# A change to a kernel

A Trainium2 kernel in raw Bass. Each change is traced through the code before it is run; then its result is given, and at the end why.

## The inputs

From the reference program:

~~~python
kernel_name = 'mk_seq_preln_d1_jaxref_r8_2db59b'
_drawn_inputs = setup_inputs
def setup_inputs(seed: int=0):
    np.random.seed(seed)
    _w = jnp.asarray
    def _L0_attn_setup():
        import jax, jax.numpy as jnp
        import numpy as np
        EMBED_DIM = 128
        key = jax.random.key(seed)
        ks = jax.random.split(key, 9)
        B, S, D = (4, 512, EMBED_DIM)
        s = 1.0 / np.sqrt(D)
        inp = {'x': jax.random.normal(ks[0], (B, S, D), dtype=jnp.float32)}
        names = ['q', 'k', 'v', 'out']
        for i, n in enumerate(names):
            inp[f'w_{n}'] = jax.random.uniform(ks[1 + 2 * i], (D, D), jnp.float32, -s, s)
            inp[f'b_{n}'] = jax.random.uniform(ks[2 + 2 * i], (D,), jnp.float32, -s, s)
        return inp
    _L0_attn_in = _L0_attn_setup()
    def _L0_ffn_setup():
        import jax, jax.numpy as jnp
        import numpy as np
        B, S, H, I, E = (2, 512, 128, 64, 8)
        key = jax.random.key(seed)
        ks = jax.random.split(key, 5)
        scale_h = 1.0 / np.sqrt(H)
        scale_i = 1.0 / np.sqrt(I)
        return {'hidden_states': jax.random.normal(ks[0], (B, S, H), dtype=jnp.float32), 'gate_w': jax.random.normal(ks[1], (E, H), dtype=jnp.float32) * scale_h, 'w_gate': jax.random.normal(ks[2], (E, I, H), dtype=jnp.float32) * scale_h, 'w_up': jax.random.normal(ks[3], (E, I, H), dtype=jnp.float32) * scale_h, 'w_down': jax.random.normal(ks[4], (E, H, I), dtype=jnp.float32) * scale_i}
    _L0_ffn_in = _L0_ffn_setup()
    _d = {'L0_attn_x': _L0_attn_in['x'], 'L0_attn_w_q': _L0_attn_in['w_q'], 'L0_attn_b_q': _L0_attn_in['b_q'], 'L0_attn_w_k': _L0_attn_in['w_k'], 'L0_attn_b_k': _L0_attn_in['b_k'], 'L0_attn_w_v': _L0_attn_in['w_v'], 'L0_attn_b_v': _L0_attn_in['b_v'], 'L0_attn_w_out': _L0_attn_in['w_out'], 'L0_attn_b_out': _L0_attn_in['b_out'], 'L0_ffn_gate_w': _L0_ffn_in['gate_w'], 'L0_ffn_w_gate': _L0_ffn_in['w_gate'], 'L0_ffn_w_up': _L0_ffn_in['w_up'], 'L0_ffn_w_down': _L0_ffn_in['w_down']}
    _x0 = _d['L0_attn_x']
    _d['L0_attn_x'] = jax.random.normal(jax.random.fold_in(jax.random.key(seed), 1), (8, 256, 128), dtype=_x0.dtype)
    del _x0
    return _d
def setup_inputs(seed=0):
    import zlib
    import numpy as np
    out = dict(_drawn_inputs(seed))
    spreads = {}
    factors = {'L0_attn_b_q': 4.869, 'L0_attn_b_k': 8.0}
    for name, (base, spread) in spreads.items():
        noise = np.random.default_rng([zlib.crc32(name.encode()), seed]).standard_normal(out[name].shape)
        drawn = base * np.exp(spread * noise) if base else spread * noise
        out[name] = jnp.asarray(drawn.astype(out[name].dtype))
    for name, factor in factors.items():
        out[name] = (out[name] * factor).astype(out[name].dtype)
    return out
~~~

## The kernel

This version passes the check below. Parts that the changes do not touch are left out, as marked.

~~~python
from contextlib import ExitStack
import concourse.bass as bass
from concourse import mybir
F32 = mybir.dt.float32
F32R = mybir.dt.float32r
BF16 = mybir.dt.bfloat16
ALU = mybir.AluOpType
ACT = mybir.ActivationFunctionType
AX_X = mybir.AxisListType.X
P = 128
D = 128
BATCHES, SEQ = 8, 256
EXPERTS, HIDDEN = 8, 64
BT = SEQ // P
TILES = BATCHES * BT
CHUNKS = EXPERTS * HIDDEN // P
PER_CHUNK = P // HIDDEN
SCALE = float(D) ** -0.5
EPS = 1e-5
PENALTY = -1e30
LOOPED = 3
AHEAD = 2 * BT
PAIRS = (BATCHES - LOOPED) // 2
WQ, WK, WV, WOT, BQ, BK, BV = 0, D, 2 * D, 3 * D, 4 * D, 4 * D + 1, 4 * D + 2
ATTN_COLS = 4 * D + 3
def layer_kernel(nc, x, attn_w, bo, gate_up_t, down_t, router_t, out):
    with ExitStack() as ctx:
        def sb(name, shape, dt=F32):
            return ctx.enter_context(nc.sbuf_tensor(name, shape, dt))
        def bank(name):
            return ctx.enter_context(nc.psum_tensor(name, [P, 512], F32))
        def sem(name):
            return ctx.enter_context(nc.semaphore(name))
        x_all = sb("x_all", [P, TILES, D])
        x_bias = sb("x_bias", [P, TILES, D])
        x_mid = sb("x_mid", [P, TILES, D])
        y_all = sb("y_all", [P, TILES, D])
        attn_sb = sb("attn_sb", [P, ATTN_COLS])
        bo_row = sb("bo_row", [1, D])
# ... lines 40 to 42 left out
        down_w = sb("down_w", [P, CHUNKS, D])
        router_w = sb("router_w", [P, EXPERTS])
        ident = sb("ident", [P, P])
        ones = sb("ones", [P, P])
        bv_wide = sb("bv_wide", [P, P])
        bq_wide = sb("bq_wide", [P, P])
# ... lines 49 to 56 left out
        out_bias = sb("out_bias", [P, D])
        qk_bias = sb("qk_bias", [P, 1])
# ... lines 59 to 93 left out
        hid_t = sb("hid_t", [P, 2, CHUNKS, SEQ])
        tanh_g = sb("tanh_g", [P, 2, SEQ])
        silu2 = sb("silu2", [P, 2, SEQ])
        turn_bank = bank("turn_bank")
# ... lines 98 to 100 left out
        attn_bank = bank("attn_bank")
        even_bank, odd_bank = bank("gate_up_even"), bank("gate_up_odd")
        down_bank = bank("down_bank")
        loop_banks = (even_bank, odd_bank, attn_bank, even_bank)
        wide_banks = (even_bank, odd_bank, score_bank, probs_bank)
        x_first_in, x_rest_in = sem("x_first_in"), sem("x_rest_in")
        attn_in, bo_in, gate_up_in, down_in, router_in = (
            sem("attn_in"), sem("bo_in"), sem("gate_up_in"), sem("down_in"), sem("router_in"))
        out_stored = sem("out_stored")
        filled, wide_set = sem("filled"), sem("wide_set")
        ident_set, penalty_set, prefer_set = sem("ident_set"), sem("penalty_set"), sem("prefer_set")
        m_multiplied, vo_w_multiplied, bias_multiplied = (
            sem("m_multiplied"), sem("vo_w_multiplied"), sem("bias_multiplied"))
        m_ready, vo_w_ready, bias_ready = sem("m_ready"), sem("vo_w_ready"), sem("bias_ready")
        split_hi, split_ready = sem("split_hi"), sem("split_ready")
        stats1_done, mv1_done, var1_done, rstd1_done, shift1_done = (
            sem("stats1_done"), sem("mv1_done"), sem("var1_done"), sem("rstd1_done"), sem("shift1_done"))
# ... lines 118 to 125 left out
        stats2_done, mv2_done, var2_done, rstd2_done, xm_done = (
            sem("stats2_done"), sem("mv2_done"), sem("var2_done"), sem("rstd2_done"), sem("xm_done"))
# ... lines 128 to 134 left out
        xs_done, xs_turned, xs_hi_ready, xs_lo_ready = (
            sem("xs_done"), sem("xs_turned"), sem("xs_hi_ready"), sem("xs_lo_ready"))
        gate_up_done, tanh_done, silu_done, hid_done = (
            sem("gate_up_done"), sem("tanh_done"), sem("silu_done"), sem("hid_done"))
        down_done, y_done = sem("down_done"), sem("y_done")
        x_dram = x.rearrange("b (h p) d -> p (b h) d", p=P)
        out_dram = out.rearrange("b (h p) d -> p (b h) d", p=P)
        def batch_tiles(buffer, b):
            return buffer[:, bass.ds(b * BT, BT), :]
        def tile_of(buffer, b, t):
            return buffer[:, bass.ds(b * BT + t, 1), :].rearrange("p a d -> p (a d)")
        def cols(t, width=P):
            return slice(t * width, (t + 1) * width)
        block = ctx.enter_context(nc.Block())
        @block.sync
        def _(sp):
            sp.dma_start(x_all[:, 0:AHEAD, :], x_dram[:, 0:AHEAD, :]).then_inc(x_first_in, 16)
            sp.dma_start(x_all[:, AHEAD:TILES, :], x_dram[:, AHEAD:TILES, :]).then_inc(x_rest_in, 16)
            sp.dma_start(down_w[:, :, :], down_t.rearrange("(c p) d -> p c d", p=P)).then_inc(down_in, 16)
            with sp.Fori(0, BATCHES) as h:
                sp.wait_ge(y_done, h + 1)
                sp.dma_start(batch_tiles(out_dram, h), batch_tiles(y_all, h)).then_inc(out_stored, 16)
            sp.wait_ge(out_stored, 16 * BATCHES)
        @block.gpsimd
        def _(pool):
            nc.gpsimd.memset(ident[:, :], 0.0).then_inc(ident_set, 1)
            pool.wait_ge(ident_set, 1)
            nc.gpsimd.affine_select(out=ident[:, :], in_=ident[:, :], compare_op=ALU.not_equal, fill=1.0,
                                    base=0, pattern=[[-1, P]], channel_multiplier=1).then_inc(ident_set, 1)
            def inverse_std1(lo, hi, step):
                pool.wait_ge(mv1_done, hi)
                nc.gpsimd.tensor_tensor(rstd1[:, lo:hi], mv1[:, lo:hi, 1], eps[:, lo:hi], ALU.add
                                        ).then_inc(var1_done, 1)
                pool.wait_ge(var1_done, step)
                nc.gpsimd.tensor_tensor(rstd1[:, lo:hi], rstd1[:, lo:hi], half_neg[:, lo:hi], ALU.pow
                                        ).then_inc(rstd1_done, 1)
            def inverse_std2(j, p):
                pool.wait_ge(mv2_done, j + 1)
                nc.gpsimd.tensor_tensor(var2[:, p, :], mv2[:, p, :, 1], eps[:, 0:BT], ALU.add
                                        ).then_inc(var2_done, 1)
                pool.wait_ge(var2_done, j + 1)
                nc.gpsimd.tensor_tensor(rstd2[:, p, :], var2[:, p, :], half_neg[:, 0:BT], ALU.pow
                                        ).then_inc(rstd2_done, 1)
            def normalise2(j, p):
                def spread(v):
                    return v.rearrange("p (t a) -> p t a", a=1).broadcast_to([P, BT, D])
                nc.gpsimd.tensor_tensor(centred[:, p, :, :], batch_tiles(x_mid, j), spread(mv2[:, p, :, 0]),
                                        ALU.subtract).then_inc(centred_done, 1)
                pool.wait_ge(centred_done, j + 1)
                nc.gpsimd.tensor_tensor(xm[:, p, :, :], centred[:, p, :, :], spread(rstd2[:, p, :]),
                                        ALU.mult).then_inc(xm_done, 1)
            def add_bias(i):
                bias = out_bias[:, :].rearrange("p (a d) -> p a d", a=1).broadcast_to([P, BT, D])
                nc.gpsimd.tensor_tensor(batch_tiles(x_bias, i), batch_tiles(x_all, i), bias, ALU.add
                                        ).then_inc(x_bias_ready, 1)
            pool.wait_ge(filled, 3)
            inverse_std1(0, AHEAD, 1)
            nc.gpsimd.memset(penalty[:, :, :, :], 0.0).then_inc(penalty_set, 1)
            pool.wait_ge(penalty_set, 1)
            nc.gpsimd.affine_select(out=penalty[:, :, :, :], in_=penalty[:, :, :, :], compare_op=ALU.not_equal,
                                    fill=PENALTY, base=0,
                                    pattern=[[-PER_CHUNK, CHUNKS], [-1, PER_CHUNK], [0, HIDDEN]],
                                    channel_multiplier=1).then_inc(penalty_set, 1)
            nc.gpsimd.iota(prefer[:, :, :], pattern=[[0, BT], [-1, EXPERTS]], base=EXPERTS,
                           channel_multiplier=0, allow_small_or_imprecise_dtypes=True).then_inc(prefer_set, 1)
            inverse_std1(AHEAD, LOOPED * BT, 2)
            inverse_std1(LOOPED * BT, TILES, 3)
            pool.wait_ge(x_rest_in, 16)
            pool.wait_ge(split_hi, 1)
            nc.gpsimd.tensor_tensor(gate_up_lo[:, :, :, :], gate_up[:, :, :, :],
                                    gate_up_hi[:, :, :, :].bitcast(F32), ALU.subtract).then_inc(split_ready, 1)
            pool.wait_ge(bias_ready, 1)
            for b in range(LOOPED):
                add_bias(b)
            for b in range(LOOPED):
# ... lines 210 to 220 left out
        def _(act):
            act.dma_start(attn_sb[:, :], attn_w).then_inc(attn_in, 16)
            act.dma_start(bo_row[:, :], bo).then_inc(bo_in, 16)
            act.dma_start(gate_up[:, :, :, :], gate_up_t.rearrange("d (a c p) -> d a c p", a=2, p=P)
                          ).then_inc(gate_up_in, 16)
            act.dma_start(router_w[:, :], router_t).then_inc(router_in, 16)
            nc.scalar.preload_act_table(ACT.Exp)
            def keep_vo_product():
                product = odd_bank
                act.wait_ge(vo_w_multiplied, 1)
                nc.scalar.activation(vo_sb[:, 0:D], product[:, 0:D], ACT.Copy)
                nc.scalar.activation(vo_sb[:, D:D + 1], product[:, D:D + 1], ACT.Copy, scale=SCALE
                                     ).then_inc(vo_w_ready, 1)
            def keep_biases():
                products = even_bank
                act.wait_ge(bias_multiplied, 1)
                nc.scalar.activation(qk_bias[:, :], products[:, D:D + 1], ACT.Copy, scale=SCALE)
                nc.scalar.activation(out_bias[:, :], products[:, 0:D], ACT.Copy).then_inc(bias_ready, 1)
            def normalise1(i, p):
                for t in range(BT):
                    tile = bass.ds(i * BT + t, 1)
                    last = nc.scalar.activation(xn[:, p, t, :], tile_of(x_all, i, t), ACT.Identity,
                                                scale=rstd1[:, tile], bias=shift1[:, tile])
                last.then_inc(xn_done, 1)
            def keep_xn(i, p, source=turn_bank):
                act.wait_ge(xn_turned, i + 1)
                nc.scalar.activation(xn_t[:, p, :], source[:, 0:SEQ], ACT.Copy).then_inc(xn_t_ready, 1)
            def keep_q(i, p, source=query_bank):
                act.wait_ge(q_multiplied, i + 1)
                nc.scalar.activation(q_t[:, p, :], source[:, 0:SEQ], ACT.Identity, scale=SCALE,
                                     bias=q_bias[:, 0:1]).then_inc(q_ready, 1)
            def keep_vo(i, p, source=probs_bank):
                act.wait_ge(vo_multiplied, i + 1)
                nc.scalar.activation(vo[:, p, :, :],
                                     source[:, 0:BT * (D + 1)].rearrange("p (t n) -> p t n", t=BT),
                                     ACT.Copy).then_inc(vo_ready, 1)
            def exponents(i, p, source=score_bank, tiles=range(BT)):
                act.wait_ge(bias_done, i + 1)
                for t in tiles:
                    last = nc.scalar.activation(probs[:, p, t, :], source[:, cols(t, SEQ)], ACT.Exp,
                                                bias=exp_bias[:, p, t:t + 1], accum_out=row_sum[:, p, t:t + 1])
                if t == BT - 1:
                    last.then_inc(exp_done, 1)
            def keep_probs(i, p, source=probs_bank):
                act.wait_ge(probs_turned, i + 1)
                nc.scalar.activation(probs_t[:, p, :, :], source[:, :].rearrange("p (j i) -> p j i", j=BT),
                                     ACT.Copy).then_inc(probs_t_ready, 1)
            def keep_xm(j, p):
                act.wait_ge(xm_turned, j + 1)
                nc.scalar.activation(xm_t[:, p, :], turn_bank[:, 0:SEQ], ACT.Copy).then_inc(xm_t_ready, 1)
            def exp_of_top(j, p):
                act.wait_ge(top_done, j + 1)
                nc.scalar.activation(exp_top[:, p, :], top[:, p, :], ACT.Exp, scale=-1.0).then_inc(top_exp_done, 1)
            def weigh_xm(j, p):
                act.wait_ge(route_w_done, j + 1)
                for t in range(BT):
                    last = nc.scalar.activation(xs[:, p, t, :], xm[:, p, t, :], ACT.Copy,
                                                scale=route_w[:, p, t:t + 1])
                last.then_inc(xs_done, 1)
            def keep_unrouted(j, p):
                act.wait_ge(unrouted_turned, j + 1)
                nc.scalar.activation(unrouted_t[:, p, :], query_bank[0:EXPERTS, 0:SEQ], ACT.Copy
                                     ).then_inc(unrouted_t_ready, 1)
            def round_xs(j, p):
                act.wait_ge(xs_turned, j + 1)
                nc.scalar.activation(xs_hi[:, p, :], turn_bank[:, 0:SEQ], ACT.Copy).then_inc(xs_hi_ready, 1)
            def tanh_of_gate(h, c, banks=loop_banks):
                act.wait_ge(gate_up_done, CHUNKS * h + c + 1)
                if c >= 2 or banks is wide_banks:
                    act.wait_ge(silu_done, CHUNKS * h + c - 1)
                nc.scalar.activation(tanh_g[:, c % 2, :], banks[c][:, 0:SEQ], ACT.Tanh, scale=0.5
                                     ).then_inc(tanh_done, 1)
            def round_weights():
                act.wait_ge(gate_up_in, 16)
                nc.scalar.activation(gate_up_hi[:, :, :, :], gate_up[:, :, :, :], ACT.Copy).then_inc(split_hi, 1)
            keep_vo_product()
            keep_xn(0, 0)
            keep_xn(1, 1, attn_bank)
            keep_q(0, 0)
            keep_vo(0, 0)
            round_weights()
            keep_biases()
            keep_q(1, 1, turn_bank)
            exponents(0, 0)
            keep_vo(1, 1, attn_bank)
            keep_xn(2, 0, even_bank)
            keep_probs(0, 0)
            keep_q(2, 0, odd_bank)
# ... lines 309 to 314 left out
            exp_of_top(0, 0)
            act.wait_ge(shift1_done, 1)
            act.wait_ge(xn_done, 3)
            normalise1(3, 1)
            weigh_xm(0, 0)
            keep_unrouted(0, 0)
            round_xs(0, 0)
            def one_pass(i, j, h, a, p):
                keep_xn(i, a, query_bank)
                keep_xm(j, a)
                tanh_of_gate(h, 0)
                keep_q(i, a)
                exp_of_top(j, a)
                keep_vo(i, a)
                tanh_of_gate(h, 1)
                exponents(i, a, tiles=[0])
                tanh_of_gate(h, 2)
                exponents(i, a, tiles=[1])
                tanh_of_gate(h, 3)
                weigh_xm(j, a)
                keep_probs(i, a)
                keep_unrouted(j, a)
                round_xs(j, a)
# ... lines 338 to 340 left out
                             1 - p, p)
                    normalise1(pair * 2 + (LOOPED + p + 1), p)
            one_pass(7, 5, 4, 1, 0)
            tanh_of_gate(5, 0, wide_banks)
            for j, h in ((6, 5), (7, 6)):
                keep_xm(j, j % 2)
                tanh_of_gate(h, 1, wide_banks)
                exp_of_top(j, j % 2)
                tanh_of_gate(h, 2, wide_banks)
                weigh_xm(j, j % 2)
                keep_unrouted(j, j % 2)
                tanh_of_gate(h, 3, wide_banks)
                round_xs(j, j % 2)
                tanh_of_gate(h + 1, 0, wide_banks)
            for c in range(1, CHUNKS):
                tanh_of_gate(7, c, wide_banks)
        @block.vector
        def _(dve):
            nc.vector.memset(eps[:, :], EPS).then_inc(filled, 1)
            nc.vector.memset(half_neg[:, :], -0.5).then_inc(filled, 1)
            nc.vector.memset(ones[:, :], 1.0).then_inc(filled, 1)
            def statistics1(lo, hi):
                for t in range(lo, hi):
                    nc.vector.bn_stats(stats1[:, t, :], x_all[:, t, :]).then_inc(stats1_done, 1)
                for t in range(lo, hi):
                    dve.wait_ge(stats1_done, t + 1)
                    nc.vector.bn_aggr(mv1[:, t, :], stats1[:, t, :]).then_inc(mv1_done, 1)
            def mean_shift(lo, hi):
                dve.wait_ge(rstd1_done, 3)
                nc.vector.scalar_tensor_tensor(out=shift1[:, lo:hi], in0=mv1[:, lo:hi, 0], scalar=-1.0,
                                               in1=rstd1[:, lo:hi], op0=ALU.mult, op1=ALU.mult
                                               ).then_inc(shift1_done, 1)
            def row_shift(i, p):
                dve.wait_ge(vo_ready, i + 1)
                nc.vector.tensor_scalar(shift[:, p, :], vo[:, p, :, D], qk_bias[:, 0:1], None, ALU.add
                                        ).then_inc(shift_done, 1)
            def row_maxima(i, p, source=score_bank):
                dve.wait_ge(scored, i + 1)
                nc.vector.tensor_reduce(neg_max[:, p, :], source[:, :].rearrange("p (t j) -> p t j", t=BT),
                                        AX_X, ALU.max, negate=True).then_inc(max_done, 1)
            def less_shift(i, p):
                dve.wait_ge(shift_done, i + 1)
                dve.wait_ge(max_done, i + 1)
                nc.vector.tensor_tensor(neg_max_less[:, p, :], neg_max[:, p, :], shift[:, p, :], ALU.subtract
                                        ).then_inc(less_done, 1)
            def exponent_bias(i, p):
                dve.wait_ge(less_done, i + 1)
                nc.vector.tensor_tensor(exp_bias[:, p, :], neg_max_less[:, p, :], shift[:, p, :], ALU.add
                                        ).then_inc(bias_done, 1)
            def row_inverse(i, p):
                dve.wait_ge(exp_done, i + 1)
                nc.vector.reciprocal(row_inv[:, p, :], row_sum[:, p, :]).then_inc(row_inv_done, 1)
            def add_attention(i, p, source=attn_bank):
                dve.wait_ge(x_bias_ready, i + 1)
                dve.wait_ge(row_inv_done, i + 1)
# ... lines 396 to 403 left out
            def statistics2(j, p):
                dve.wait_ge(x_mid_done, j + 1)
                carry_wait()
                for t in range(BT):
                    last = nc.vector.bn_stats(stats2[:, p, t, :], tile_of(x_mid, j, t))
                last.then_inc(stats2_done, 1)
            def moments2(j, p):
                dve.wait_ge(stats2_done, j + 1)
                carry_wait()
                for t in range(BT):
                    last = nc.vector.bn_aggr(mv2[:, p, t, :], stats2[:, p, t, :])
                last.then_inc(mv2_done, 1)
            def normalise1(i, p):
                for t in range(BT):
                    last = nc.vector.tensor_scalar(xn[:, p, t, :], x_all[:, i * BT + t, :],
                                                   mv1[:, i * BT + t, 0:1], rstd1[:, i * BT + t:i * BT + t + 1],
                                                   ALU.subtract, ALU.mult)
                last.then_inc(xn_done, 1)
            def choose_expert(j, p, source=query_bank):
                logits = source[:, 0:BT * EXPERTS].rearrange("p (t e) -> p t e", t=BT)
                def spread(v):
                    return v[:, p, :].rearrange("p (t a) -> p t a", a=1).broadcast_to([P, BT, EXPERTS])
                dve.wait_ge(logits_done, j + 1)
                nc.vector.tensor_reduce(top[:, p, :], logits, AX_X, ALU.max).then_inc(top_done, 1)
                dve.wait_ge(top_done, j + 1)
                nc.vector.tensor_tensor(is_top[:, p, :, :], logits, spread(top), ALU.is_equal
                                        ).then_inc(is_top_done, 1)
                dve.wait_ge(is_top_done, j + 1)
                nc.vector.tensor_tensor(ranked[:, p, :, :], is_top[:, p, :, :], prefer[:, :, :], ALU.mult
                                        ).then_inc(ranked_done, 1)
                dve.wait_ge(ranked_done, j + 1)
                nc.vector.tensor_reduce(first[:, p, :], ranked[:, p, :, :], AX_X, ALU.max).then_inc(first_done, 1)
                dve.wait_ge(first_done, j + 1)
                nc.vector.tensor_tensor(unrouted[:, p, :, :], ranked[:, p, :, :], spread(first), ALU.not_equal
                                        ).then_inc(unrouted_done, 1)
            def one_and_exp_of_top(j, p):
                dve.wait_ge(top_exp_done, j + 1)
                nc.vector.tensor_scalar(exp_top1[:, p, :], exp_top[:, p, :], 1.0, None, ALU.add
                                        ).then_inc(exp_top1_done, 1)
            def weight_of_expert(j, p):
                dve.wait_ge(exp_top1_done, j + 1)
                nc.vector.reciprocal(route_w[:, p, :], exp_top1[:, p, :]).then_inc(route_w_done, 1)
            def rest_of_xs(j, p):
                dve.wait_ge(xs_hi_ready, j + 1)
                nc.vector.tensor_tensor(xs_lo[:, p, :], turn_bank[:, 0:SEQ], xs_hi[:, p, :].bitcast(F32),
                                        ALU.subtract).then_inc(xs_lo_ready, 1)
            def hidden(h, p, c, banks=loop_banks):
                gate_up_bank = banks[c]
                dve.wait_ge(tanh_done, CHUNKS * h + c + 1)
                nc.vector.scalar_tensor_tensor(out=silu2[:, c % 2, :], in0=tanh_g[:, c % 2, :], scalar=1.0,
                                               in1=gate_up_bank[:, 0:SEQ], op0=ALU.add, op1=ALU.mult
                                               ).then_inc(silu_done, 1)
                dve.wait_ge(silu_done, CHUNKS * h + c + 1)
                nc.vector.scalar_tensor_tensor(out=hid_t[:, p, c, :], in0=gate_up_bank[:, SEQ:2 * SEQ], scalar=0.5,
                                               in1=silu2[:, c % 2, :], op0=ALU.mult, op1=ALU.mult
                                               ).then_inc(hid_done, 1)
            def add_experts(h):
                dve.wait_ge(down_done, h + 1)
                nc.vector.tensor_tensor(batch_tiles(y_all, h),
                                        down_bank[:, 0:BT * D].rearrange("p (t d) -> p t d", t=BT),
                                        batch_tiles(x_mid, h), ALU.add).then_inc(y_done, 1)
            def keep_m():
                dve.wait_ge(m_multiplied, 1)
                nc.vector.tensor_copy(m_sb[:, :], even_bank[:, 0:D]).then_inc(m_ready, 1)
                nc.vector.tensor_scalar(q_bias[:, :], even_bank[:, D:D + 1], SCALE, None, ALU.mult
                                        ).then_inc(m_ready, 1)
            dve.wait_ge(x_first_in, 16)
            statistics1(0, AHEAD)
            dve.wait_ge(attn_in, 16)
            nc.vector.tensor_copy(bv_wide[:, :], attn_sb[:, BV:BV + 1].broadcast_to([P, P])).then_inc(wide_set, 1)
            nc.vector.tensor_copy(bq_wide[:, :], attn_sb[:, BQ:BQ + 1].broadcast_to([P, P])).then_inc(wide_set, 1)
            keep_m()
            dve.wait_ge(rstd1_done, 1)
            normalise1(0, 0)
            normalise1(1, 1)
            dve.wait_ge(x_rest_in, 16)
            statistics1(AHEAD, LOOPED * BT)
            statistics1(LOOPED * BT, LOOPED * BT + 4)
            statistics1(LOOPED * BT + 4, TILES)
            row_maxima(0, 0)
            dve.wait_ge(bias_ready, 1)
            row_shift(0, 0)
            less_shift(0, 0)
            exponent_bias(0, 0)
            dve.wait_ge(rstd1_done, 2)
            normalise1(2, 0)
            row_maxima(1, 1, down_bank)
            row_shift(1, 1)
# ... lines 492 to 515 left out
            def one_pass(i, j, h, a, p):
                hidden(h, p, 0)
                choose_expert(j, a, attn_bank)
                row_maxima(i, a)
                row_shift(i, a)
                one_and_exp_of_top(j, a)
                less_shift(i, a)
                weight_of_expert(j, a)
                exponent_bias(i, a)
                hidden(h, p, 1)
                hidden(h, p, 2)
                hidden(h, p, 3)
                row_inverse(i, a)
                rest_of_xs(j, a)
# ... lines 530 to 537 left out
            one_pass(7, 5, 4, 1, 0)
            add_attention(7, 1)
            add_experts(4)
            hidden(5, 1, 0, wide_banks)
            statistics2(7, 1)
            moments2(7, 1)
            for j, h in ((6, 5), (7, 6)):
                choose_expert(j, j % 2)
                one_and_exp_of_top(j, j % 2)
                weight_of_expert(j, j % 2)
                hidden(h, h % 2, 1, wide_banks)
                hidden(h, h % 2, 2, wide_banks)
                rest_of_xs(j, j % 2)
                hidden(h, h % 2, 3, wide_banks)
                hidden(h + 1, 1 - h % 2, 0, wide_banks)
                add_experts(h)
            for c in range(1, CHUNKS):
                hidden(7, 1, c, wide_banks)
            add_experts(7)
        @block.tensor
        def _(pe):
            wq, wk, wv, wo_t = (attn_sb[:, w:w + D] for w in (WQ, WK, WV, WOT))
            def m_product():
                pe.wait_ge(attn_in, 16)
                nc.tensor.matmul(even_bank[:, 0:D], wq, wk, start=True, stop=True)
                nc.tensor.matmul(even_bank[:, D:D + 1], wk, attn_sb[:, BQ:BQ + 1], start=True, stop=True
                                 ).then_inc(m_multiplied, 1)
            def vo_product():
                nc.tensor.matmul(odd_bank[:, 0:D], wv, wo_t, start=True, stop=True)
                nc.tensor.matmul(odd_bank[:, D:D + 1], wq, attn_sb[:, BK:BK + 1], start=True, stop=True
                                 ).then_inc(vo_w_multiplied, 1)
            def bias_products():
                biases = even_bank
                pe.wait_ge(m_ready, 2)
                pe.wait_ge(wide_set, 2)
                nc.tensor.matmul(biases[:, D:D + 1], bq_wide[:, :], attn_sb[:, BK:BK + 1], start=True, stop=True)
                pe.wait_ge(filled, 3)
                pe.wait_ge(bo_in, 16)
                nc.tensor.matmul(biases[:, 0:D], bv_wide[:, :], wo_t, start=True, stop=False)
                nc.tensor.matmul(biases[:, 0:D], ones[0:1, :], bo_row[:, :], start=False, stop=True
                                 ).then_inc(bias_multiplied, 1)
            def turn(source, p, done, target=turn_bank):
                for t in range(BT):
                    last = nc.tensor.transpose(target[:, cols(t)], source[:, p, t, :], ident[:, :])
                last.then_inc(done, 1)
            def turn_xn(i, p, target=turn_bank):
                pe.wait_ge(xn_done, i + 1)
                turn(xn, p, xn_turned, target)
            def query(i, p, target=query_bank):
                pe.wait_ge(xn_t_ready, i + 1)
                nc.tensor.matmul(target[:, 0:SEQ], m_sb[:, :], xn_t[:, p, :], start=True, stop=True
                                 ).then_inc(q_multiplied, 1)
            def value(i, p, target=probs_bank):
                pe.wait_ge(xn_t_ready, i + 1)
                for t in range(BT):
                    last = nc.tensor.matmul(target[:, cols(t, D + 1)], xn_t[:, p, cols(t)], vo_sb[:, :],
                                            start=True, stop=True)
                last.then_inc(vo_multiplied, 1)
            def scores(i, p, target=score_bank):
                pe.wait_ge(q_ready, i + 1)
                for t in range(BT):
                    last = nc.tensor.matmul(target[:, cols(t, SEQ)], q_t[:, p, cols(t)], xn_t[:, p, :],
                                            start=True, stop=True)
                last.then_inc(scored, 1)
            def turn_probs(i, p, target=probs_bank):
                pe.wait_ge(vo_ready, i + 1)
                pe.wait_ge(exp_done, i + 1)
# ... lines 605 to 616 left out
            def turn_xm(j, p):
                pe.wait_ge(xm_done, j + 1)
                turn(xm, p, xm_turned)
            def logits(j, p, target=query_bank):
                pe.wait_ge(xm_t_ready, j + 1)
                for t in range(BT):
                    last = nc.tensor.matmul(target[:, cols(t, EXPERTS)], xm_t[:, p, cols(t)],
                                            router_w[:, :], start=True, stop=True)
                last.then_inc(logits_done, 1)
            def turn_unrouted(j, p):
                pe.wait_ge(unrouted_done, j + 1)
                for t in range(BT):
                    last = nc.tensor.transpose(query_bank[0:EXPERTS, cols(t)], unrouted[:, p, t, :], ident[:, :])
                last.then_inc(unrouted_turned, 1)
            def turn_xs(j, p):
                pe.wait_ge(xs_done, j + 1)
                turn(xs, p, xs_turned)
            def gate_and_up(h, p, c, banks=loop_banks):
                target = banks[c]
                if c == 0:
                    pe.wait_ge(xs_lo_ready, h + 1)
                    pe.wait_ge(unrouted_t_ready, h + 1)
                if banks is wide_banks:
                    pe.wait_ge(hid_done, max(CHUNKS * 5, CHUNKS * h + c + 1 - CHUNKS))
                elif banks[c] in banks[:c]:
                    pe.wait_ge(hid_done, CHUNKS * h + banks.index(banks[c]) + 1)
                for which in range(2):
                    half = target[:, cols(which, SEQ)]
                    w_hi, w_lo = gate_up_hi[:, which, c, :], gate_up_lo[:, which, c, :]
                    if which == 0:
                        nc.tensor.matmul(half, penalty[:, c, :, :].rearrange("e s i -> e (s i)"),
                                         unrouted_t[:, p, :], start=True, stop=False)
                    nc.tensor.matmul(half, w_lo, xs_hi[:, p, :], start=(which == 1), stop=False)
                    nc.tensor.matmul(half, w_hi, xs_lo[:, p, :], start=False, stop=False)
                    last = nc.tensor.matmul(half, w_hi, xs_hi[:, p, :], start=False, stop=True)
                last.then_inc(gate_up_done, 1)
            def down(h, p, t, chunks):
                pe.wait_ge(hid_done, CHUNKS * h + chunks[-1] + 1)
                for c in chunks:
                    last = nc.tensor.matmul(down_bank[:, cols(t)], hid_t[:, p, c, cols(t)], down_w[:, c, :],
                                            start=(c == 0), stop=(c == CHUNKS - 1))
                if t == BT - 1 and c == CHUNKS - 1:
                    last.then_inc(down_done, 1)
            every = list(range(CHUNKS))
            m_product()
            vo_product()
            pe.wait_ge(ident_set, 2)
            turn_xn(0, 0)
            turn_xn(1, 1, attn_bank)
            query(0, 0)
            pe.wait_ge(vo_w_ready, 1)
            value(0, 0)
            scores(0, 0)
            bias_products()
            query(1, 1, turn_bank)
            value(1, 1, attn_bank)
            scores(1, 1, down_bank)
            pe.wait_ge(bias_ready, 1)
            turn_xn(2, 0, even_bank)
            turn_probs(0, 0)
            query(2, 0, odd_bank)
            value(2, 0, turn_bank)
            attend(0, 0)
            scores(2, 0, even_bank)
# ... lines 681 to 693 left out
            def one_pass(i, j, h, a, p):
                pe.wait_ge(unrouted_t_ready, h + 1)
                turn_xn(i, a, query_bank)
                pe.wait_ge(xs_lo_ready, h + 1)
                turn_xm(j, a)
                gate_and_up(h, p, 0)
                query(i, a)
                pe.wait_ge(x_mid_done, i)
                logits(j, a, attn_bank)
                value(i, a)
                scores(i, a)
                gate_and_up(h, p, 1)
                pe.wait_ge(is_top_done, j + 1)
                gate_and_up(h, p, 2)
                gate_and_up(h, p, 3)
                turn_unrouted(j, a)
                down(h, p, 0, [0, 1])
                turn_probs(i, a)
                down(h, p, 0, [2])
                turn_xs(j, a)
                down(h, p, 0, [3])
                attend(i, a)
                down(h, p, 1, every)
            with pe.Fori(0, PAIRS) as pair:
                for p in range(2):
                    one_pass(pair * 2 + (LOOPED + p), pair * 2 + (LOOPED + p - 2), pair * 2 + (LOOPED + p - 3),
                             1 - p, p)
            one_pass(7, 5, 4, 1, 0)
            gate_and_up(5, 1, 0, wide_banks)
            for j, h in ((6, 5), (7, 6)):
                turn_xm(j, j % 2)
                gate_and_up(h, h % 2, 1, wide_banks)
                logits(j, j % 2)
                gate_and_up(h, h % 2, 2, wide_banks)
                gate_and_up(h, h % 2, 3, wide_banks)
                turn_unrouted(j, j % 2)
                turn_xs(j, j % 2)
                down(h, h % 2, 0, every[:-1])
                gate_and_up(h + 1, 1 - h % 2, 0, wide_banks)
                down(h, h % 2, 0, every[-1:])
                down(h, h % 2, 1, every)
            for c in every[1:]:
                gate_and_up(7, 1, c, wide_banks)
            pe.wait_ge(y_done, 7)
            down(7, 1, 0, every[:-1])
            down(7, 1, 0, every[-1:])
            down(7, 1, 1, every)
def kernel(**inputs):
    import numpy as np
    import concourse.bacc as bacc
# ... lines 744 to 760 left out
    for name, a in arrays.items():
        a = np.ascontiguousarray(a)
        sent[f"in_{name}"] = a
        args.append(nc.dram_tensor(f"in_{name}", a.shape, mybir.dt.from_np(a.dtype), kind="ExternalInput").ap())
    out = nc.dram_tensor("out_x", [BATCHES, SEQ, D], F32, kind="ExternalOutput").ap()
# ... lines 766 to 769 left out
~~~

## The check

Each version is built for the chip and then run in the instruction-level simulator with its race detector on. The run must end, and the outputs must be finite and agree with the reference within bounds. A version can fail by a data race, a semaphore race, a deadlock, NaN or inf, wrong values, a read of memory that it has not written, or a refusal by the build. The simulator fills memory that was never written with NaN and refuses most reads of bytes that still belong to an earlier tile.

## Change 1, to the kernel above

~~~diff
--- before.py
+++ after.py
@@ -102,6 +102,7 @@
         even_bank, odd_bank = bank("gate_up_even"), bank("gate_up_odd")
         down_bank = bank("down_bank")
         loop_banks = (even_bank, odd_bank, attn_bank, even_bank)
+        last_down_banks = (turn_bank, attn_bank)
         wide_banks = (even_bank, odd_bank, score_bank, probs_bank)
         x_first_in, x_rest_in = sem("x_first_in"), sem("x_rest_in")
         attn_in, bo_in, gate_up_in, down_in, router_in = (
@@ -109,9 +110,10 @@
         out_stored = sem("out_stored")
         filled, wide_set = sem("filled"), sem("wide_set")
         ident_set, penalty_set, prefer_set = sem("ident_set"), sem("penalty_set"), sem("prefer_set")
-        m_multiplied, vo_w_multiplied, bias_multiplied = (
-            sem("m_multiplied"), sem("vo_w_multiplied"), sem("bias_multiplied"))
-        m_ready, vo_w_ready, bias_ready = sem("m_ready"), sem("vo_w_ready"), sem("bias_ready")
+        m_multiplied, vo_w_multiplied = sem("m_multiplied"), sem("vo_w_multiplied")
+        qk_bias_multiplied, out_bias_multiplied = sem("qk_bias_multiplied"), sem("out_bias_multiplied")
+        m_ready, vo_w_ready = sem("m_ready"), sem("vo_w_ready")
+        qk_bias_ready, out_bias_ready = sem("qk_bias_ready"), sem("out_bias_ready")
         split_hi, split_ready = sem("split_hi"), sem("split_ready")
         stats1_done, mv1_done, var1_done, rstd1_done, shift1_done = (
             sem("stats1_done"), sem("mv1_done"), sem("var1_done"), sem("rstd1_done"), sem("shift1_done"))
@@ -151,9 +153,11 @@
             sp.dma_start(x_all[:, 0:AHEAD, :], x_dram[:, 0:AHEAD, :]).then_inc(x_first_in, 16)
             sp.dma_start(x_all[:, AHEAD:TILES, :], x_dram[:, AHEAD:TILES, :]).then_inc(x_rest_in, 16)
             sp.dma_start(down_w[:, :, :], down_t.rearrange("(c p) d -> p c d", p=P)).then_inc(down_in, 16)
-            with sp.Fori(0, BATCHES) as h:
+            with sp.Fori(0, BATCHES - 1) as h:
                 sp.wait_ge(y_done, h + 1)
                 sp.dma_start(batch_tiles(out_dram, h), batch_tiles(y_all, h)).then_inc(out_stored, 16)
+            sp.wait_ge(y_done, BATCHES - 1 + BT)
+            sp.dma_start(batch_tiles(out_dram, BATCHES - 1), batch_tiles(y_all, BATCHES - 1)).then_inc(out_stored, 16)
             sp.wait_ge(out_stored, 16 * BATCHES)
         @block.gpsimd
         def _(pool):
@@ -188,7 +192,8 @@
                 nc.gpsimd.tensor_tensor(batch_tiles(x_bias, i), batch_tiles(x_all, i), bias, ALU.add
                                         ).then_inc(x_bias_ready, 1)
             pool.wait_ge(filled, 3)
-            inverse_std1(0, AHEAD, 1)
+            inverse_std1(0, BT, 1)
+            inverse_std1(BT, AHEAD, 2)
             nc.gpsimd.memset(penalty[:, :, :, :], 0.0).then_inc(penalty_set, 1)
             pool.wait_ge(penalty_set, 1)
             nc.gpsimd.affine_select(out=penalty[:, :, :, :], in_=penalty[:, :, :, :], compare_op=ALU.not_equal,
@@ -197,13 +202,13 @@
                                     channel_multiplier=1).then_inc(penalty_set, 1)
             nc.gpsimd.iota(prefer[:, :, :], pattern=[[0, BT], [-1, EXPERTS]], base=EXPERTS,
                            channel_multiplier=0, allow_small_or_imprecise_dtypes=True).then_inc(prefer_set, 1)
-            inverse_std1(AHEAD, LOOPED * BT, 2)
-            inverse_std1(LOOPED * BT, TILES, 3)
+            inverse_std1(AHEAD, LOOPED * BT, 3)
+            inverse_std1(LOOPED * BT, TILES, 4)
             pool.wait_ge(x_rest_in, 16)
             pool.wait_ge(split_hi, 1)
             nc.gpsimd.tensor_tensor(gate_up_lo[:, :, :, :], gate_up[:, :, :, :],
                                     gate_up_hi[:, :, :, :].bitcast(F32), ALU.subtract).then_inc(split_ready, 1)
-            pool.wait_ge(bias_ready, 1)
+            pool.wait_ge(out_bias_ready, 1)
             for b in range(LOOPED):
                 add_bias(b)
             for b in range(LOOPED):
@@ -231,11 +236,12 @@
                 nc.scalar.activation(vo_sb[:, 0:D], product[:, 0:D], ACT.Copy)
                 nc.scalar.activation(vo_sb[:, D:D + 1], product[:, D:D + 1], ACT.Copy, scale=SCALE
                                      ).then_inc(vo_w_ready, 1)
-            def keep_biases():
-                products = even_bank
-                act.wait_ge(bias_multiplied, 1)
-                nc.scalar.activation(qk_bias[:, :], products[:, D:D + 1], ACT.Copy, scale=SCALE)
-                nc.scalar.activation(out_bias[:, :], products[:, 0:D], ACT.Copy).then_inc(bias_ready, 1)
+            def keep_qk_bias():
+                act.wait_ge(qk_bias_multiplied, 1)
+                nc.scalar.activation(qk_bias[:, :], even_bank[:, 0:1], ACT.Copy, scale=SCALE).then_inc(qk_bias_ready, 1)
+            def keep_out_bias():
+                act.wait_ge(out_bias_multiplied, 1)
+                nc.scalar.activation(out_bias[:, :], odd_bank[:, 0:D], ACT.Copy).then_inc(out_bias_ready, 1)
             def normalise1(i, p):
                 for t in range(BT):
                     tile = bass.ds(i * BT + t, 1)
@@ -297,11 +303,12 @@
             keep_xn(0, 0)
             keep_xn(1, 1, attn_bank)
             keep_q(0, 0)
+            keep_qk_bias()
             keep_vo(0, 0)
             round_weights()
-            keep_biases()
             keep_q(1, 1, turn_bank)
             exponents(0, 0)
+            keep_out_bias()
             keep_vo(1, 1, attn_bank)
             keep_xn(2, 0, even_bank)
             keep_probs(0, 0)
@@ -341,19 +348,24 @@
                              1 - p, p)
                     normalise1(pair * 2 + (LOOPED + p + 1), p)
             one_pass(7, 5, 4, 1, 0)
+            keep_xm(6, 0)
             tanh_of_gate(5, 0, wide_banks)
+            exp_of_top(6, 0)
+            tanh_of_gate(5, 1, wide_banks)
             for j, h in ((6, 5), (7, 6)):
-                keep_xm(j, j % 2)
-                tanh_of_gate(h, 1, wide_banks)
-                exp_of_top(j, j % 2)
+                weigh_xm(j, j % 2)
                 tanh_of_gate(h, 2, wide_banks)
-                weigh_xm(j, j % 2)
                 keep_unrouted(j, j % 2)
                 tanh_of_gate(h, 3, wide_banks)
                 round_xs(j, j % 2)
                 tanh_of_gate(h + 1, 0, wide_banks)
-            for c in range(1, CHUNKS):
-                tanh_of_gate(7, c, wide_banks)
+                if j == 6:
+                    keep_xm(7, 1)
+                tanh_of_gate(h + 1, 1, wide_banks)
+                if j == 6:
+                    exp_of_top(7, 1)
+            tanh_of_gate(7, 2, wide_banks)
+            tanh_of_gate(7, 3, wide_banks)
         @block.vector
         def _(dve):
             nc.vector.memset(eps[:, :], EPS).then_inc(filled, 1)
@@ -366,7 +378,7 @@
                     dve.wait_ge(stats1_done, t + 1)
                     nc.vector.bn_aggr(mv1[:, t, :], stats1[:, t, :]).then_inc(mv1_done, 1)
             def mean_shift(lo, hi):
-                dve.wait_ge(rstd1_done, 3)
+                dve.wait_ge(rstd1_done, 4)
                 nc.vector.scalar_tensor_tensor(out=shift1[:, lo:hi], in0=mv1[:, lo:hi, 0], scalar=-1.0,
                                                in1=rstd1[:, lo:hi], op0=ALU.mult, op1=ALU.mult
                                                ).then_inc(shift1_done, 1)
@@ -414,6 +426,7 @@
                     last = nc.vector.bn_aggr(mv2[:, p, t, :], stats2[:, p, t, :])
                 last.then_inc(mv2_done, 1)
             def normalise1(i, p):
+                dve.wait_ge(rstd1_done, i + 1)
                 for t in range(BT):
                     last = nc.vector.tensor_scalar(xn[:, p, t, :], x_all[:, i * BT + t, :],
                                                    mv1[:, i * BT + t, 0:1], rstd1[:, i * BT + t:i * BT + t + 1],
@@ -457,6 +470,11 @@
                 nc.vector.scalar_tensor_tensor(out=hid_t[:, p, c, :], in0=gate_up_bank[:, SEQ:2 * SEQ], scalar=0.5,
                                                in1=silu2[:, c % 2, :], op0=ALU.mult, op1=ALU.mult
                                                ).then_inc(hid_done, 1)
+            def add_last_experts():
+                for t, source in enumerate(last_down_banks):
+                    dve.wait_ge(down_done, BATCHES + t)
+                    nc.vector.tensor_tensor(y_all[:, TILES - BT + t, :], source[:, cols(t)],
+                                            x_mid[:, TILES - BT + t, :], ALU.add).then_inc(y_done, 1)
             def add_experts(h):
                 dve.wait_ge(down_done, h + 1)
                 nc.vector.tensor_tensor(batch_tiles(y_all, h),
@@ -468,24 +486,23 @@
                 nc.vector.tensor_scalar(q_bias[:, :], even_bank[:, D:D + 1], SCALE, None, ALU.mult
                                         ).then_inc(m_ready, 1)
             dve.wait_ge(x_first_in, 16)
-            statistics1(0, AHEAD)
+            statistics1(0, BT)
+            statistics1(BT, AHEAD)
             dve.wait_ge(attn_in, 16)
             nc.vector.tensor_copy(bv_wide[:, :], attn_sb[:, BV:BV + 1].broadcast_to([P, P])).then_inc(wide_set, 1)
             nc.vector.tensor_copy(bq_wide[:, :], attn_sb[:, BQ:BQ + 1].broadcast_to([P, P])).then_inc(wide_set, 1)
+            normalise1(0, 0)
             keep_m()
-            dve.wait_ge(rstd1_done, 1)
-            normalise1(0, 0)
             normalise1(1, 1)
             dve.wait_ge(x_rest_in, 16)
             statistics1(AHEAD, LOOPED * BT)
             statistics1(LOOPED * BT, LOOPED * BT + 4)
             statistics1(LOOPED * BT + 4, TILES)
+            dve.wait_ge(qk_bias_ready, 1)
+            row_shift(0, 0)
             row_maxima(0, 0)
-            dve.wait_ge(bias_ready, 1)
-            row_shift(0, 0)
             less_shift(0, 0)
             exponent_bias(0, 0)
-            dve.wait_ge(rstd1_done, 2)
             normalise1(2, 0)
             row_maxima(1, 1, down_bank)
             row_shift(1, 1)
@@ -538,22 +555,28 @@
             one_pass(7, 5, 4, 1, 0)
             add_attention(7, 1)
             add_experts(4)
-            hidden(5, 1, 0, wide_banks)
             statistics2(7, 1)
             moments2(7, 1)
+            choose_expert(6, 0)
+            one_and_exp_of_top(6, 0)
+            weight_of_expert(6, 0)
+            hidden(5, 1, 0, wide_banks)
             for j, h in ((6, 5), (7, 6)):
-                choose_expert(j, j % 2)
-                one_and_exp_of_top(j, j % 2)
-                weight_of_expert(j, j % 2)
                 hidden(h, h % 2, 1, wide_banks)
+                rest_of_xs(j, j % 2)
                 hidden(h, h % 2, 2, wide_banks)
-                rest_of_xs(j, j % 2)
                 hidden(h, h % 2, 3, wide_banks)
                 hidden(h + 1, 1 - h % 2, 0, wide_banks)
-                add_experts(h)
-            for c in range(1, CHUNKS):
-                hidden(7, 1, c, wide_banks)
-            add_experts(7)
+                if j == 6:
+                    choose_expert(7, 1)
+                    one_and_exp_of_top(7, 1)
+                    weight_of_expert(7, 1)
+                    add_experts(5)
+            hidden(7, 1, 1, wide_banks)
+            hidden(7, 1, 2, wide_banks)
+            add_experts(6)
+            hidden(7, 1, 3, wide_banks)
+            add_last_experts()
         @block.tensor
         def _(pe):
             wq, wk, wv, wo_t = (attn_sb[:, w:w + D] for w in (WQ, WK, WV, WOT))
@@ -566,16 +589,18 @@
                 nc.tensor.matmul(odd_bank[:, 0:D], wv, wo_t, start=True, stop=True)
                 nc.tensor.matmul(odd_bank[:, D:D + 1], wq, attn_sb[:, BK:BK + 1], start=True, stop=True
                                  ).then_inc(vo_w_multiplied, 1)
-            def bias_products():
-                biases = even_bank
+            def qk_bias_product():
                 pe.wait_ge(m_ready, 2)
                 pe.wait_ge(wide_set, 2)
-                nc.tensor.matmul(biases[:, D:D + 1], bq_wide[:, :], attn_sb[:, BK:BK + 1], start=True, stop=True)
+                nc.tensor.matmul(even_bank[:, 0:1], bq_wide[:, :], attn_sb[:, BK:BK + 1], start=True, stop=True
+                                 ).then_inc(qk_bias_multiplied, 1)
+            def out_bias_product():
+                pe.wait_ge(vo_w_ready, 1)
+                nc.tensor.matmul(odd_bank[:, 0:D], bv_wide[:, :], wo_t, start=True, stop=False)
                 pe.wait_ge(filled, 3)
                 pe.wait_ge(bo_in, 16)
-                nc.tensor.matmul(biases[:, 0:D], bv_wide[:, :], wo_t, start=True, stop=False)
-                nc.tensor.matmul(biases[:, 0:D], ones[0:1, :], bo_row[:, :], start=False, stop=True
-                                 ).then_inc(bias_multiplied, 1)
+                nc.tensor.matmul(odd_bank[:, 0:D], ones[0:1, :], bo_row[:, :], start=False, stop=True
+                                 ).then_inc(out_bias_multiplied, 1)
             def turn(source, p, done, target=turn_bank):
                 for t in range(BT):
                     last = nc.tensor.transpose(target[:, cols(t)], source[:, p, t, :], ident[:, :])
@@ -650,12 +675,12 @@
                     nc.tensor.matmul(half, w_hi, xs_lo[:, p, :], start=False, stop=False)
                     last = nc.tensor.matmul(half, w_hi, xs_hi[:, p, :], start=False, stop=True)
                 last.then_inc(gate_up_done, 1)
-            def down(h, p, t, chunks):
+            def down(h, p, t, chunks, target=down_bank):
                 pe.wait_ge(hid_done, CHUNKS * h + chunks[-1] + 1)
                 for c in chunks:
-                    last = nc.tensor.matmul(down_bank[:, cols(t)], hid_t[:, p, c, cols(t)], down_w[:, c, :],
+                    last = nc.tensor.matmul(target[:, cols(t)], hid_t[:, p, c, cols(t)], down_w[:, c, :],
                                             start=(c == 0), stop=(c == CHUNKS - 1))
-                if t == BT - 1 and c == CHUNKS - 1:
+                if c == CHUNKS - 1 and (t == BT - 1 or target is not down_bank):
                     last.then_inc(down_done, 1)
             every = list(range(CHUNKS))
             m_product()
@@ -664,16 +689,18 @@
             turn_xn(0, 0)
             turn_xn(1, 1, attn_bank)
             query(0, 0)
+            qk_bias_product()
             pe.wait_ge(vo_w_ready, 1)
             value(0, 0)
             scores(0, 0)
-            bias_products()
             query(1, 1, turn_bank)
             value(1, 1, attn_bank)
+            out_bias_product()
             scores(1, 1, down_bank)
-            pe.wait_ge(bias_ready, 1)
+            pe.wait_ge(qk_bias_ready, 1)
             turn_xn(2, 0, even_bank)
             turn_probs(0, 0)
+            pe.wait_ge(out_bias_ready, 1)
             query(2, 0, odd_bank)
             value(2, 0, turn_bank)
             attend(0, 0)
@@ -719,25 +746,34 @@
                     one_pass(pair * 2 + (LOOPED + p), pair * 2 + (LOOPED + p - 2), pair * 2 + (LOOPED + p - 3),
                              1 - p, p)
             one_pass(7, 5, 4, 1, 0)
+            pe.wait_ge(xs_lo_ready, 6)
+            turn_xm(6, 0)
             gate_and_up(5, 1, 0, wide_banks)
+            logits(6, 0)
+            gate_and_up(5, 1, 1, wide_banks)
             for j, h in ((6, 5), (7, 6)):
-                turn_xm(j, j % 2)
-                gate_and_up(h, h % 2, 1, wide_banks)
-                logits(j, j % 2)
                 gate_and_up(h, h % 2, 2, wide_banks)
                 gate_and_up(h, h % 2, 3, wide_banks)
                 turn_unrouted(j, j % 2)
                 turn_xs(j, j % 2)
-                down(h, h % 2, 0, every[:-1])
                 gate_and_up(h + 1, 1 - h % 2, 0, wide_banks)
-                down(h, h % 2, 0, every[-1:])
-                down(h, h % 2, 1, every)
-            for c in every[1:]:
-                gate_and_up(7, 1, c, wide_banks)
-            pe.wait_ge(y_done, 7)
-            down(7, 1, 0, every[:-1])
-            down(7, 1, 0, every[-1:])
-            down(7, 1, 1, every)
+                if j == 6:
+                    turn_xm(7, 1)
+                    down(h, h % 2, 0, every[:-1])
+                    gate_and_up(h + 1, 1 - h % 2, 1, wide_banks)
+                    logits(7, 1)
+                    down(h, h % 2, 0, every[-1:])
+                    down(h, h % 2, 1, every)
+            pe.wait_ge(y_done, 6)
+            down(6, 0, 0, every[:-1])
+            gate_and_up(7, 1, 1, wide_banks)
+            down(6, 0, 0, every[-1:])
+            gate_and_up(7, 1, 2, wide_banks)
+            gate_and_up(7, 1, 3, wide_banks)
+            down(6, 0, 1, every)
+            for c in every:
+                for t, target in enumerate(last_down_banks):
+                    down(7, 1, t, [c], target)
 def kernel(**inputs):
     import numpy as np
     import concourse.bacc as bacc
~~~

### Trace

1. Hunks in order.
 - `last_down_banks = (turn_bank, attn_bank)` is new.
 - `bias_multiplied`/`bias_ready` become a qk pair and an out pair of semaphores.
 - The SP store loop runs 7 trips, then a last store waits for `BATCHES - 1 + BT`.
 - Pool: `inverse_std1` runs in four steps; `add_bias` follows `out_bias_ready`.
 - ACT: `keep_qk_bias` reads `even_bank[:, 0:1]`, `keep_out_bias` reads `odd_bank[:, 0:D]`; the tail is reordered.
 - DVE: `mean_shift` waits 4, `normalise1` waits `i + 1`, `normalise1(0, 0)` precedes `keep_m`; `add_last_experts` is new; the tail is reordered.
 - PE: bias products split and moved; `down` takes a target; the tail is reordered, with the last `down` in two banks.

2. `rstd1_done` counts. Pool's steps 1 to 4 wait `mv1_done` 2, 4, 6, 16 and their own `var1_done` 1 to 4. DVE `normalise1(0,0)`, `(1,1)`, `(2,0)` wait 1, 2, 3, which are tiles 0-1, 2-3, 4-5. `mean_shift` waits 4, which covers tiles 6-15. Could a DVE call with i of 4 or more hang? ACT normalises 3, and its loop does 4 to 7 through `LOOPED + p + 1`, so DVE has only 0 to 2. Pool step 3 needs statistics that DVE issues after `normalise1(1,1)`, which needs only step 2. No cycle.

3. Does `query(0,0)` still read a finished `m_sb`? `normalise1(0,0)` no longer follows `keep_m`, so `xn_done` 1 proves nothing about it. But PE runs `turn_xn(1, 1, attn_bank)` first, with `pe.wait_ge(xn_done, i + 1)` = 2, and `normalise1(1,1)` follows `keep_m` on DVE. The Trainium skill's Vector page says the next op does not start until the pipe empties, with a caveat about a same-engine read that has no semaphore. Here the reader is PE, behind the semaphore of a later DVE op on a FIFO queue. `q_bias` is read by ACT after `q_multiplied` 1, so it is covered too. `keep_m` needs `m_multiplied`, issued by PE before any wait on `xn_done`. Closed by the wait for 2.

4. `qk_bias_product` waits `m_ready` 2, so DVE has read both ranges of `even_bank`, and `wide_set` 2. It writes column 0 with `start=True`. ACT reads column 0 after `qk_bias_multiplied`. The next write of `even_bank`, `turn_xn(2, 0, even_bank)`, stands behind `pe.wait_ge(qk_bias_ready, 1)`. DVE waits `qk_bias_ready` before `row_shift(0, 0)`. The bytes agree in name and column.

5. `out_bias_product` waits `vo_w_ready` 1, so `odd_bank` has been read. `bv_wide` is covered by the earlier `wide_set` wait, `ones` and `bo_row` by `filled` 3 and `bo_in` 16. The pair is start, then accumulate, with nothing else in that bank between. `query(2, 0, odd_bank)` waits `out_bias_ready`. ACT reaches `keep_out_bias` after `exponents(0,0)`, which needs `bias_done` 1: DVE needs `scored` 1, `vo_ready` 1 and `qk_bias_ready`, all earlier on PE and ACT. ACT's `keep_q(1,1)` needs `query(1,1)`, whose `xn_t_ready` 2 is already given. No cycle at start-up.

6. Tail start on PE. `pe.wait_ge(xs_lo_ready, 6)` frees `turn_bank` from ACT and DVE before `turn_xm(6, 0)`. `gate_and_up(5,1,0)` waits `unrouted_t_ready` 6, so `query_bank` is free for `logits(6,0)`, and `hid_done` 20. Chunks 1 to 3 also wait 20. Are `score_bank` and `probs_bank` free? `xs_lo_ready` 6 follows `round_xs(5)`, which follows `exponents(7)` and `keep_probs(7)` on ACT; DVE's `row_maxima(7)` precedes `rest_of_xs(5)`. Free. `add_attention` and `attend` are partly left out; `carry_wait` is left out too.

7. Does the crossing of ACT and DVE hang? DVE `choose_expert(6)` needs `logits_done` 7, which needs `keep_xm(6)`, first on ACT. `one_and_exp_of_top(6)` needs ACT past `tanh_of_gate(5,0)`: `gate_up_done` 21, `silu_done` 19, already met. Then `hidden(5,1,0)` needs `tanh_done` 21. `tanh_of_gate(5,2)` waits silu 21; `tanh_of_gate(5,3)` waits 22, given by `hidden(5,1,1)`, which stands before `rest_of_xs(6)` on DVE. `rest_of_xs(6)` waits `xs_hi_ready` 7, after `tanh_of_gate(5,3)`. Consistent.

8. Middle trip, j = 6. `gate_and_up(6,0,0)` waits `xs_lo_ready` 7, `unrouted_t_ready` 7, `hid_done` 21. Then `turn_xm(7,1)` finds `turn_bank` read. `down(5,1,0,[0,1,2])` waits `hid_done` 23; those increments follow `add_experts(4)` on DVE, so `down_bank` is free. `logits(7)` waits `xm_t_ready` 8 from `keep_xm(7)`, after `tanh_of_gate(6,0)`, which waits `gate_up_done` 25 and silu 23. `tanh_of_gate(6,1)` waits 26 and silu 24, then `exp_of_top(7)`. DVE does `hidden(6,0,0)` and `choose_expert(7)`, then `add_experts(5)` on `down_done` 6; PE issues that `down` after `logits(7)` with `hid_done` 24. Progress holds.

9. Trip j = 7. `gate_and_up(6,0,2)` and 3 wait `hid_done` 23 and 24. ACT `tanh_of_gate(6,2)` and 3 wait silu 25 and 26; DVE gives 26 by `hidden(6,0,1)` before `rest_of_xs(7)`. `gate_and_up(7,1,0)` waits `xs_lo_ready` 8 and `hid_done` 25. `hidden(7,1,0)` overwrites slot 1 of `hid_t`, last read by `down(5)`: `add_experts(5)` waited `down_done` 6 earlier on DVE. Slot 0 is likewise guarded by `add_experts(4)`. Parity slots of `xs_hi`, `xs_lo`, `unrouted_t` at 1 are rewritten only after `turn_unrouted(7)` and `turn_xs(7)`, behind all of `gate_and_up(5)` on PE, whose matmuls complete in order.

10. The end of PE. `pe.wait_ge(y_done, 6)` frees `down_bank`; `add_experts(5)` is not behind it. `down(6)` waits 27, then 28; `gate_and_up(7,1,1..3)` wait 26, 27, 28. None needs `hidden(7, ...)`. `down_done` 7 serves `add_experts(6)`, placed before `hidden(7,1,3)`, and its `down` waits only for `hid_done` 28. ACT `tanh_of_gate(7,1)` to 3 wait silu 28, 29, 30. No cycle.

11. Are the two interleaved last groups safe from the clearing of written-bits? The PSUM page has a start clear its whole bank in the written quadrants; the groups stand in separate banks, `turn_bank` and `attn_bank`, each with one start at c = 0. `turn_bank` was freed by `xs_lo_ready` 8. `attn_bank` was last read by `add_attention(7)`, before `hid_done` 29 on DVE. DVE reads `turn_bank` only after `down_done` 8, when PE may still write `attn_bank`: another bank.

12. Counts at the end. `c == CHUNKS - 1 and (... target is not down_bank)` increments for t = 0 and t = 1, giving 8 and 9; `add_last_experts` waits `BATCHES + t` = 8, 9. `y_done` is 7 plus 2 = 9; SP's loop waits 1 to 7, then 9. Eight stores make `out_stored` 128. Operands are `[P, 128]`, one PSUM input, f32 out to SBUF tiles 14 and 15, matching cols 0 and 1.

13. Forecast: no fault found. The riskiest new access is the last `down` into `attn_bank` and `turn_bank`; `pe.wait_ge(hid_done, CHUNKS * h + chunks[-1] + 1)` and the `xs_lo_ready` 8 wait close it. The early `m_sb` read is closed by `xn_done` 2. What remains is the left-out lines.

Verdict before the run: it passes the check (chance of passing: 88 in 100).

### Result

The version passed the check.

## Why change 1 passed

A near version failed with a data race:

~~~text
PsumBankConflict: PSUM bank conflict (core 0): PE WRITE(turn_bank) and the earlier Activation READ(turn_bank) both use PSUM bank 0, partitions 0-31, and nothing orders them: the earlier instruction is Activation instruction #123 and engine PE is only synchronized with Activation instructions through #121.
Prior Instruction I-463 : ACT Activation wait:S[xs_turned]>=6 out=[dt.float32r@xs_hi_set+256:[[512, 128], [1, 256]]] in=[dt.float32@turn_bank_set:[[512, 128], [1, 256]], 0, 1, 0] func=ActivationFunctionType.Copy  update:S[xs_hi_ready]++1
[cut]
~~~

From that version to this one:

~~~diff
--- before.py
+++ after.py
@@ -747,4 +747,5 @@
                              1 - p, p)
             one_pass(7, 5, 4, 1, 0)
+            pe.wait_ge(xs_lo_ready, 6)
             turn_xm(6, 0)
             gate_and_up(5, 1, 0, wide_banks)
~~~

One place where this change can break is the start of the tail. The change hoists `turn_xm(6, 0)` ahead of `gate_and_up(5, 1, 0, wide_banks)`. `turn_xm` itself waits only on `xm_done`, which says nothing about who still reads `turn_bank`. There `round_xs(5)` on ACT and `rest_of_xs(5)` on DVE read the product of `turn_xs(5)`.

The line that holds is `pe.wait_ge(xs_lo_ready, 6)`. `rest_of_xs(5)` makes that increment after its own read, and it first waits for `xs_hi_ready` 6, so both reads are over.

The near version lacks exactly this line. Its message names PE writing `turn_bank` and ACT reading it under `wait:S[xs_turned]>=6` with an update of `xs_hi_ready`: that is `round_xs(5)`, Activation instruction #123, while PE is synchronized only through #121. The PE instruction is not named; it is likely the first transpose of `turn_xm(6, 0)`.

In the kernel before the change, `gate_and_up(5, 1, 0, wide_banks)` stood first, and its `pe.wait_ge(xs_lo_ready, h + 1)` for `c == 0` gave the same protection.

The rule comes from the message and the Trainium skill's PSUM page: two engines on one bank and quadrant must be ordered by a semaphore. The chip itself was not run.

The trace in hindsight. The forecast was right. Step 6 decided it: it took `pe.wait_ge(xs_lo_ready, 6)` as what frees `turn_bank` from ACT and DVE before `turn_xm(6, 0)`, and the near version's message confirms that this line is needed. 

The recount agrees: `gate_and_up` waits for `hid_done` 20 at batch 5, 21 to 24 at batch 6 and 25 to 28 at batch 7; `down_done` ends at 9, `y_done` at 9, `out_stored` at 128.

Step 11's claim about `attn_bank` leans on the partly left-out `add_attention`, and step 6 admits the left-out lines. The pass settles in the simulator the doubts about deadlock and about the two last banks.

To carry over. When a PE write to a shared PSUM bank is moved ahead of a call that contained a wait, check whether that inner wait was what ordered the write after the bank's ACT and DVE readers, and whether an equal wait now stands before the moved write.
